# A change to a kernel

A Trainium2 kernel in raw Bass. Each change is traced through the code before it is run; then its result is given, and at the end why.

## The inputs

From the reference program:

~~~python
kernel_name = 'mk_conv_seq_d1_conv_nchw256_a8ae09'
_drawn_inputs = setup_inputs
def setup_inputs(seed: int = 0):
    np.random.seed(seed)
    _w = jnp.asarray
    def _rec_inputs():
        import jax
        import jax.numpy as jnp
        _gk = jax.random.key(seed)
        x = -0.000125 + 0.9999 * jax.random.normal(jax.random.fold_in(_gk, 1), (8, 256, 128, 128), jnp.float32)
        return x
    x = _rec_inputs()
    def _L0_conv_setup():
        import jax, jax.numpy as jnp
        import numpy as np
        M = 7
        EPS = 1e-08
        def _aniso_kernels(params):
            theta = jnp.arctan2(params[:, 0], params[:, 1]) / 2.0 + jnp.pi / 2.0
            lam1 = jnp.exp(params[:, 2])
            lam2 = 1.0 / (lam1 + EPS)
            lin = jnp.linspace(-(M // 2), M // 2, M, dtype=params.dtype)
            yy, xx = jnp.meshgrid(lin, lin, indexing='ij')
            cos_t = jnp.cos(theta)[:, None, None]
            sin_t = jnp.sin(theta)[:, None, None]
            x_rot = xx * cos_t + yy * sin_t
            y_rot = -xx * sin_t + yy * cos_t
            k = jnp.exp(-(x_rot ** 2 / (2.0 * lam1[:, None, None] ** 2) + y_rot ** 2 / (2.0 * lam2[:, None, None] ** 2)))
            return k / (k.sum(axis=(1, 2), keepdims=True) + EPS)
        key = jax.random.key(seed)
        ks = jax.random.split(key, 6)
        B, C, H, W = (8, 256, 128, 128)
        return {'x': jax.random.normal(ks[0], (B, C, H, W), dtype=jnp.float32), 'w1': jax.random.normal(ks[1], (M * M, 32), dtype=jnp.float32) * 0.1, 'b1': jnp.zeros((32,), dtype=jnp.float32), 'w2': jax.random.normal(ks[2], (32, 3), dtype=jnp.float32) * 0.1, 'b2': jnp.zeros((3,), dtype=jnp.float32), 'wr': jax.random.normal(ks[3], (256, 256), dtype=jnp.float32) * (1.0 / 16.0)}
    _L0_conv_all = _L0_conv_setup()
    _L0_conv_in = {k: v for k, v in _L0_conv_all.items() if k in ('w1', 'b1', 'w2', 'b2', 'wr', )}
    del _L0_conv_all
    return {
        "x": x,
        "L0_conv_w1": _L0_conv_in["w1"],
        "L0_conv_b1": _L0_conv_in["b1"],
        "L0_conv_w2": _L0_conv_in["w2"],
        "L0_conv_b2": _L0_conv_in["b2"],
        "L0_conv_wr": _L0_conv_in["wr"],
    }
def setup_inputs(seed=0):
    import zlib
    import numpy as np
    out = dict(_drawn_inputs(seed))
    spreads = {'L0_conv_b1': (0.0, 0.324), 'L0_conv_b2': (0.0, 0.1)}
    factors = {'L0_conv_w1': 4.141}
    for name, (base, spread) in spreads.items():
        noise = np.random.default_rng([zlib.crc32(name.encode()), seed]).standard_normal(out[name].shape)
        drawn = base * np.exp(spread * noise) if base else spread * noise
        out[name] = jnp.asarray(drawn.astype(out[name].dtype))
    for name, factor in factors.items():
        out[name] = (out[name] * factor).astype(out[name].dtype)
    return out
~~~

## The kernel

This version passes the check below. Parts that the changes do not touch are left out, as marked.

~~~python
from contextlib import ExitStack
import numpy as np
import concourse.bass as bass
from concourse import mybir
F32 = mybir.dt.float32
BF16 = mybir.dt.bfloat16
ALU = mybir.AluOpType
ACT = mybir.ActivationFunctionType
AX = mybir.AxisListType
P = 128
NB, C, H, W = 8, 256, 128, 128
KS = 7
R = 3
EPS = 1e-8
TH = 2.0 * np.pi / 128
CH = C // P
NR = 7
GROUPS = 16
TILES = 32
ROWS = H // TILES
XS = 4
OS = 3
QC = 16
HC = QC // 2
CHUNKS = C // QC
EARLY_FRONT = 4
EARLY_ROWS = 10
REPS = 6
KROWS = REPS * 2 * NR
PARTS = [(0, 0), (0, 1), (0, 2), (1, 0), (1, 1), (2, 0)]
CENTRE_PAIRS = 25
TERMS = [(0, 1, 0, 1, 1), (0, -1, 1, 1, 2), (0, 1, 0, 2, 3), (0, -1, 1, 2, 4), (0, 1, 0, 3, 5), (0, -1, 1, 3, 6),
# ... lines 33 to 37 left out
SCALES = [-1, 1, -2, 2]
def term_rounds():
    rounds, left = [], list(TERMS)
    while left:
        seen, now = set(), []
        for t in list(left):
            if t[0] not in seen:
                seen.add(t[0])
                now.append(t)
                left.remove(t)
        rounds.append(now)
    return rounds
ROUNDS = term_rounds()
def waves(sign):
    n = np.arange(P)
    s = np.where(n % 2 == 1, float(sign), 1.0)
    cols = [s]
    for q in range(1, R + 1):
        cols += [s * np.cos(TH * q * n), s * np.sin(TH * q * n)]
    return np.stack(cols, 1)
def wrapped():
    v = np.zeros((KS, NR, NR), complex)
    def wave(q, s):
        u = np.zeros(NR, complex)
        if q == 0:
            u[0] = 1
        else:
            u[2 * abs(q) - 1] = 1
            u[2 * abs(q)] = s * 1j * np.sign(q)
        return u
# ... lines 68 to 73 left out
CORNER_PAIRS = [(a, b) for a in range(R + 1, KS) for b in range(KS) if b != R]
def bf16_bits(a):
    bits = a.astype(np.float32).view(np.uint32).astype(np.uint64)
    return ((bits + 0x7FFF + ((bits >> 16) & 1)) >> 16).astype(np.uint16)
def bf16_parts(a):
    parts, rest = [], a.astype(np.float64)
    for _ in range(3):
        p = (bf16_bits(rest).astype(np.uint32) << 16).view(np.float32).astype(np.float64)
        parts.append(p)
        rest = rest - p
    return parts
def tables():
    low, nyq = waves(1), waves(-1)
    m, d = np.arange(P), np.arange(-R, R + 1)
    proj_n = np.zeros((P, 32))
    proj_n[:, 0:NR], proj_n[:, NR:2 * NR] = low, nyq
    proj_m = np.zeros((P, 32))
    proj_m[:, 0:NR] = nyq
    trig = np.stack([np.cos(TH * np.outer(d, m)), np.sin(TH * np.outer(d, m))], 1)
    xx, yy = np.zeros((P, 63)), np.zeros((P, 63))
    f = np.arange(49)
    xx[:, :49], yy[:, :49] = f % KS - R, f // KS - R
    xx[:KS, 49:56], yy[:KS, 49:56] = d[None, :], d[:, None]
    xx[:KS, 56:63], yy[:KS, 56:63] = d[:, None], d[None, :]
    v = wrapped()
    corner = np.zeros((49, len(CORNER_PAIRS), 49))
    for i, (a, b) in enumerate(CORNER_PAIRS):
        for aa, bb in ((a, b), (KS - 1 - a, KS - 1 - b)):
            t = np.einsum("rp,sq->pqrs", v[aa], v[bb]).real
            corner[:, i, :] += t.reshape(49, 49)
    e = [p.T for p in bf16_parts(nyq)]
    waves_n = np.zeros((REPS, 2, NR, P))
    waves_m = np.zeros((REPS, 2, NR, P))
    for i, (_, part) in enumerate(PARTS):
        waves_n[i, 0] = e[part]
        waves_m[i, 1] = e[part]
    waves_n, waves_m = waves_n.reshape(KROWS, P), waves_m.reshape(KROWS, P)
    f32 = lambda a: np.ascontiguousarray(a.astype(np.float32))
    bf = lambda a: np.ascontiguousarray(bf16_bits(a))
    return {
        "proj_n": f32(proj_n), "proj_m": f32(proj_m), "nyq_t": f32(nyq.T), "trig": f32(trig),
        "grid": f32(np.stack([xx, yy], 1)), "corner": f32(corner), "ident": f32(np.eye(P)),
        "ident_bf": bf(np.eye(P)), "waves_n": bf(waves_n), "waves_m": bf(waves_m),
    }
def build(nc, x, w1a, w1b, b1, w2, b2, wrt, tab, out):
    with ExitStack() as ctx:
        def sb(name, shape, dt=F32):
            return ctx.enter_context(nc.sbuf_tensor(name, shape, dt))
        def sem(name):
            return ctx.enter_context(nc.semaphore(name))
        zt = sb("zt", [P, H, C])
        xin = sb("xin", [P, XS, 1024])
        shared = sb("shared", [P, OS * 1024])
        xo = shared[:, :].rearrange("p (s f) -> p s f", s=OS)
        parts = [shared[:, i * 672:(i + 1) * 672].bitcast(BF16).rearrange("p (o k r) -> p o k r", o=QC, k=REPS)
                 for i in range(2)]
        spread = shared[0:KROWS, 1344:2368].bitcast(BF16).rearrange("p (o f) -> p o f", o=QC)
        rest = shared[:, 2368:2816].rearrange("p (s o r) -> p s o r", s=2, o=QC)
        beta = sb("beta", [P, 2 * NR, C])
        gd = sb("gd", [P, 2 * NR, C])
        dproj = sb("dproj", [P, NR, C])
        raw = sb("raw", [P, 2, 512])
        proj_n = sb("proj_n_sb", [P, 32])
        proj_m = sb("proj_m_sb", [P, 32])
        nyq_t = sb("nyq_t_sb", [NR, P])
        trig = sb("trig_sb", [KS, 2, P])
        grid = sb("grid_sb", [P, 2, 63])
        corner = sb("corner_sb", [49, len(CORNER_PAIRS), 49])
# ... lines 142 to 155 left out
        wt = sb("wt", [P, H])
# ... lines 157 to 159 left out
        taken = [0]
        def scratch(rows, n):
            taken[0] += n
            assert taken[0] <= NR * C
            return flat[0:rows, taken[0] - n:taken[0]]
# ... lines 165 to 175 left out
        ps = ctx.enter_context(nc.psum_tensor("ps", [P, 8, 512], F32))
        turned_parts = [ps[0:KROWS, 4 + i, :].bitcast(BF16).rearrange("p (o f) -> p o f", o=QC // 2) for i in range(2)]
        const_in = sem("const_in")
        const_set = sem("const_set")
        xin_in = [sem(f"xin_in{i}") for i in range(XS)]
        xres_in = [sem(f"xres_in{i}") for i in range(OS)]
        stored = [sem(f"stored{i}") for i in range(OS)]
        raw_mm, raw_sb, trn_mm, trn_sb = sem("raw_mm"), sem("raw_sb"), sem("trn_mm"), sem("trn_sb")
        z_mm, z_sb = sem("z_mm"), sem("z_sb")
        turn_mm, out_add = sem("turn_mm"), sem("out_add")
        wz_done = sem("wz_done")
        delta_done = sem("delta_done")
        gamma_done = sem("gamma_done")
        lead_set, rest_set, mid_set, low_set = sem("lead_set"), sem("rest_set"), sem("mid_set"), sem("low_set")
        split_mm, split_sb = sem("split_mm"), sem("split_sb")
# ... lines 191 to 200 left out
        kap_mm, kap_sb, init_mm, init_sb = sem("kap_mm"), sem("kap_sb"), sem("init_mm"), sem("init_sb")
        dve_step = sem("dve_step")
        shared_free = sem("shared_free")
        turn_read = sem("turn_read")
        dproj_free = sem("dproj_free")
        passed = sem("passed")
        consts = [(proj_n, tab["proj_n"]), (proj_m, tab["proj_m"]), (nyq_t, tab["nyq_t"]), (trig, tab["trig"]),
                  (grid, tab["grid"]), (corner, tab["corner"]), (ident, tab["ident"]),
                  (ident_bf, tab["ident_bf"].bitcast(BF16)), (waves_n, tab["waves_n"].bitcast(BF16)),
                  (waves_m, tab["waves_m"].bitcast(BF16)), (wrt_sb, wrt),
                  (w1a_sb, w1a), (w1b_sb, w1b), (b1_sb, b1), (w2_sb, w2), (b2_sb, b2)]
        CONST_READY = 16 * len(consts)
        TURNS = 2 * TILES
        slot_tiles = [len(range(s, TILES, OS)) for s in range(OS)]
        ring_tiles = 2 * TILES // XS
        def front_base(k):
            return k * (2 * GROUPS)
        block_ctx = ctx.enter_context(nc.Block())
        def own_wait(engine):
            engine.sem_inc(passed, 1)
        @block_ctx.sync
        def _(sp):
            for dst, src in consts:
                sp.dma_start(dst[:], src).then_inc(const_in, 16)
            def front_load(k, first):
                for u in range(TILES):
                    if u >= XS:
                        sp.wait_ge(raw_mm, front_base(k) + (u - XS) // 2 + 1)
                    elif not first:
                        sp.wait_ge(z_mm, k * TURNS - 2 * (XS - u) + 2)
                    sp.dma_start(xin[:, u % XS, :].rearrange("p (c m) -> p c m", c=8),
                                 x[k, 8 * u:8 * u + 8, :, :].rearrange("c n m -> n c m")).then_inc(xin_in[u % XS], 16)
            def mix_load(k):
                for t in range(TILES):
                    if t >= XS:
                        sp.wait_ge(z_mm, k * TURNS + 2 * (t - XS) + 2)
                    else:
                        sp.wait_ge(raw_mm, front_base(k) + (TILES + t - XS) // 2 + 1)
                    sp.dma_start(xin[:, t % XS, :].rearrange("p (h f) -> p h f", h=CH),
                                 x[k, :, ROWS * t:ROWS * (t + 1), :].rearrange("(h c) n m -> c h (n m)", h=CH))\
                      .then_inc(xin_in[t % XS], 16)
            front_load(0, True)
            mix_load(0)
            with sp.Fori(0, NB - 1) as k:
                front_load(k + 1, False)
                mix_load(k + 1)
        @block_ctx.gpsimd
        def _(pool):
            def store(k, t):
                pool.wait_ge(out_add, k * TURNS + 2 * t + 2)
                own_wait(pool)
                pool.dma_start(out[k, :, ROWS * t:ROWS * (t + 1), :].rearrange("(h c) n m -> c h (n m)", h=CH),
                               xo[:, t % OS, :].rearrange("p (h f) -> p h f", h=CH)).then_inc(stored[t % OS], 16)
            def turn_io(k):
                pool.wait_ge(corr_mm, (k + 1) * 2 * CHUNKS)
                for t in range(TILES):
                    if t >= OS:
                        pool.wait_ge(stored[t % OS], 16 * (k * slot_tiles[t % OS] + t // OS))
                    own_wait(pool)
                    pool.dma_start(xo[:, t % OS, :].rearrange("p (h f) -> p h f", h=CH),
                                   x[k, :, ROWS * t:ROWS * (t + 1), :].rearrange("(h c) n m -> c h (n m)", h=CH))\
                        .then_inc(xres_in[t % OS], 16)
                    if t >= 1:
                        store(k, t - 1)
                store(k, TILES - 1)
                for s in range(OS):
                    pool.wait_ge(stored[s], 16 * (k + 1) * slot_tiles[s])
                pool.sem_inc(shared_free, 1)
            pool.sem_inc(shared_free, 1)
            with pool.Fori(0, NB - 1) as k:
                turn_io(k)
            turn_io(NB - 1)
            for s in range(OS):
                pool.wait_ge(stored[s], 16 * NB * slot_tiles[s])
        @block_ctx.tensor
        def _(pe):
            mm = nc.tensor.matmul
            tr = nc.tensor.transpose
            def front_project(k, g):
                if g >= 1:
                    pe.wait_ge(raw_sb, front_base(k) + g)
                for j in range(4):
                    u = 2 * g + j // 2
                    if j % 2 == 0:
                        pe.wait_ge(xin_in[u % XS], 16 * (k * ring_tiles + u // XS + 1))
                    last = mm(ps[32 * j:32 * j + 32, 6, :], proj_n[:],
                              xin[:, u % XS, 512 * (j % 2):512 * (j % 2) + 512], start=True, stop=True)
                last.then_inc(raw_mm, 1)
            def front_turn(k, g):
                pe.wait_ge(raw_sb, front_base(k) + g + 1)
                if g >= 1:
                    pe.wait_ge(trn_sb, front_base(k) + g)
                for i in range(4):
                    last = tr(ps[:, 7, P * i:P * (i + 1)], raw[:, g % 2, P * i:P * (i + 1)], ident[:])
                last.then_inc(trn_mm, 1)
            def project_m(k):
                base = front_base(k) + GROUPS
                def turn(g):
                    pe.wait_ge(raw_sb, base + g + 1)
                    if g >= 2:
                        pe.wait_ge(trn_sb, base + g - 1)
                    for i in range(4):
                        last = tr(ps[:, g % 2, P * i:P * (i + 1)], raw[:, g % 2, i:512:4], ident[:])
                    last.then_inc(trn_mm, 1)
                pe.wait_ge(z_sb, (k + 1) * TURNS)
                pe.wait_ge(init_sb, (k + 1) * 4)
                for g in range(GROUPS):
                    if g >= 2:
                        pe.wait_ge(raw_sb, base + g - 1)
                    for j in range(4):
                        o = 16 * g + 4 * j
                        last = mm(ps[32 * j:32 * j + 32, 4 + g % 2, :], proj_m[:], zt[:, :, o:o + 4],
                                  start=True, stop=True)
                    last.then_inc(raw_mm, 1)
                    if g >= 1:
                        turn(g - 1)
                turn(GROUPS - 1)
            def corr(k, front_too):
                def split_turn(q, half):
                    if half == 0:
                        pe.wait_ge(low_set, k * CHUNKS + q + 1)
                    if q >= 1:
                        pe.wait_ge(split_sb, k * 2 * CHUNKS + 2 * q - 1 + half)
                    for o in range(HC):
                        last = tr(turned_parts[half][:, o, :],
                                  parts[q % 2][:, HC * half + o, :, :].rearrange("p k r -> p (k r)"), ident_bf[:])
                    last.then_inc(split_mm, 1)
                def add_up(q, half):
                    if q >= 1:
                        pe.wait_ge(corr_add, k * 2 * CHUNKS + 2 * q - 1 + half)
                    pe.wait_ge(split_sb, k * 2 * CHUNKS + 2 * q + half + 1)
                    for o in range(HC * half, HC * (half + 1)):
                        if o % 4 == 0:
                            mm(ps[:, o // 4, :], waves_m[:], spread[:, o:o + 4, :].rearrange("p o f -> p (o f)"),
                               start=True, stop=True)
                        last = mm(ps[:, o // 4, P * (o % 4):P * (o % 4 + 1)], spread[:, o, :], waves_n[:],
                                  start=False, stop=True, skip_group_check=True)
                    last.then_inc(corr_mm, 1)
                pe.wait_ge(trn_sb, front_base(k) + 2 * GROUPS)
                pe.wait_ge(turn_read, k + 1)
                for q in range(-1, CHUNKS):
                    g = EARLY_FRONT + q + 1
                    for half in range(2):
                        if q + 1 < CHUNKS:
                            split_turn(q + 1, half)
                        if q >= 0:
                            add_up(q, half)
                        if front_too and g < GROUPS:
                            (front_project, front_turn)[half](k + 1, g)
            def turn(k, t):
                for h in range(CH):
                    if t == 0:
                        if h == 0:
                            pe.wait_ge(corr_add, (k + 1) * 2 * CHUNKS)
                    else:
                        pe.wait_ge(out_add, k * TURNS + 2 * t - 1 + h)
                    for i in range(ROWS):
                        last = tr(ps[:, 2 + h, P * i:P * (i + 1)], zt[:, ROWS * t + i, P * h:P * (h + 1)], ident[:])
                    last.then_inc(turn_mm, 1)
            def mix(k, t):
                u = TILES + t
                pe.wait_ge(xin_in[u % XS], 16 * (k * ring_tiles + u // XS + 1))
                for pair in range(2):
                    if t >= 1:
                        pe.wait_ge(z_sb, k * TURNS + 2 * t - 1 + pair)
                    for i in range(2):
                        for h in range(CH):
                            row = 512 * h + P * (2 * pair + i)
                            last = mm(ps[:, pair, C * i:C * (i + 1)], xin[:, u % XS, row:row + P],
                                      wrt_sb[:, h, :], start=(h == 0), stop=(h == CH - 1))
                    last.then_inc(z_mm, 1)
            def small(k, t):
                if t == 0:
                    pe.wait_ge(trn_sb, front_base(k) + GROUPS)
                    for h in range(CH):
                        for r in range(NR):
                            last = mm(ps[:, 5, 49 * h + NR * r:49 * h + NR * (r + 1)], beta[:, r, P * h:P * (h + 1)],
                                      proj_n[:, 0:NR], start=True, stop=True)
                    last.then_inc(stat_mm, 1)
                if t < NR:
                    if t >= 1:
# ... lines 382 to 400 left out
                if t == 4:
# ... lines 402 to 404 left out
                    mm(ps[0:32, 5, 104:105], w1b_sb[:], cen[0:CENTRE_PAIRS - 1, :],
                       start=False, stop=True).then_inc(hid_mm, 1)
                if t == 5:
                    pe.wait_ge(hid_set, k + 1)
                    mm(ps[:, 5, 108:111], hid_rep, w2_sb[:], start=True, stop=False)
                    mm(ps[:, 5, 108:111], ones[0:1, :], b2_sb[:], start=False, stop=True).then_inc(par_mm, 1)
                if t == 9:
                    pe.wait_ge(kern_set, k + 1)
# ... lines 413 to 423 left out
                if t == 11:
                    pe.wait_ge(bmix_sb, (k + 1) * NR)
                    for h in range(CH):
                        for r in range(NR):
                            last = mm(ps[:, 7, 49 * h + NR * r:49 * h + NR * (r + 1)], gd[:, NR + r, P * h:P * (h + 1)],
                                      proj_m[:, 0:NR], start=True, stop=True)
                    last.then_inc(eps_mm, 1)
                if t == 12:
                    pe.wait_ge(eps_set, k + 1)
# ... lines 433 to 436 left out
                if 16 <= t < 20:
# ... lines 438 to 450 left out
                    if i >= 1:
                        pe.wait_ge(init_sb, 4 * k + i)
                    mm(ps[:, 7, 0:C * len(rows)], nyq_t[:], raw[0:NR, i % 2, 0:C * len(rows)],
                       start=True, stop=True).then_inc(init_mm, 1)
            pe.wait_ge(const_in, CONST_READY)
            pe.wait_ge(const_set, 2)
            for g in range(GROUPS):
                front_project(0, g)
                front_turn(0, g)
            for t in range(TILES):
                mix(0, t)
                small(0, t)
# ... lines 463 to 477 left out
        def _(act):
            def copy(o, i):
                return nc.scalar.activation(o, i, ACT.Copy)
            def group_to_sbuf(base, g, bank):
                act.wait_ge(raw_mm, base + g + 1)
                if g >= 2:
                    act.wait_ge(trn_mm, base + g - 1)
                copy(raw[:, g % 2, :], ps[:, bank, :]).then_inc(raw_sb, 1)
            def turned_group(base, g, bank, rows, dst):
                act.wait_ge(trn_mm, base + g + 1)
                copy(dst[:, :, 16 * g:16 * g + 16].rearrange("p r (j i) -> p r j i", j=4),
                     ps[:, bank, :].rearrange("p (i j r) -> p r j i", i=4, j=4)[:, 0:rows, :, :])\
                    .then_inc(trn_sb, 1)
            def front_group(k, g):
                group_to_sbuf(front_base(k), g, 6)
            def front_turned(k, g):
                turned_group(front_base(k), g, 7, 2 * NR, beta[:, :, :])
            def project_m(k):
                base = front_base(k) + GROUPS
                act.wait_ge(dproj_free, k + 1)
                for g in range(GROUPS):
                    group_to_sbuf(base, g, 4 + g % 2)
                    if g >= 1:
                        turned_group(base, g - 1, (g - 1) % 2, NR, dproj[:, :, :])
                turned_group(base, GROUPS - 1, (GROUPS - 1) % 2, NR, dproj[:, :, :])
            def corr(k, front_too):
                gv = gd[:, :, :].rearrange("p r o -> p o r")
                def lead(q):
                    if q >= 2:
                        act.wait_ge(split_mm, k * 2 * CHUNKS + 2 * q - 2)
                    src = gv[:, QC * q:QC * (q + 1), :].unsqueeze(2).broadcast_to([P, QC, 3, 2 * NR])
                    copy(parts[q % 2][:, :, 0:3, :], src).then_inc(lead_set, 1)
                def middle(q):
                    act.wait_ge(rest_set, k * CHUNKS + q + 1)
                    src = rest[:, q % 2, :, :].unsqueeze(2).broadcast_to([P, QC, 2, 2 * NR])
                    copy(parts[q % 2][:, :, 3:5, :], src).then_inc(mid_set, 1)
                def turned(q, half):
                    act.wait_ge(split_mm, k * 2 * CHUNKS + 2 * q + half + 1)
                    if q >= 1:
                        act.wait_ge(corr_mm, k * 2 * CHUNKS + 2 * q - 1 + half)
                    copy(spread[:, HC * half:HC * (half + 1), :], turned_parts[half]).then_inc(split_sb, 1)
                act.wait_ge(gamma_done, k + 1)
                act.wait_ge(delta_done, k + 1)
                act.wait_ge(shared_free, k + 1)
                lead(0)
                lead(1)
                middle(0)
                for q in range(-1, CHUNKS):
                    g = EARLY_FRONT + q + 1
                    if q + 1 < CHUNKS:
                        turned(q + 1, 0)
                    if front_too and EARLY_FRONT < g <= GROUPS:
                        front_turned(k + 1, g - 1)
                    if q + 2 < CHUNKS:
                        middle(q + 2)
                    if front_too and g < GROUPS:
                        front_group(k + 1, g)
                    if q + 1 < CHUNKS:
                        turned(q + 1, 1)
                    if q + 3 < CHUNKS:
                        lead(q + 3)
            def z_rows(k, t):
                for pair in range(2):
                    act.wait_ge(z_mm, k * TURNS + 2 * t + pair + 1)
                    n = ROWS * t + 2 * pair
                    copy(zt[:, n:n + 2, :], ps[:, pair, :].rearrange("p (n o) -> p n o", n=2)).then_inc(z_sb, 1)
            def small(k, t):
                if t < NR:
                    act.wait_ge(bturn_mm, k * NR + t + 1)
                    if t >= 2:
                        act.wait_ge(bmix_mm, k * NR + t - 1)
                    copy(raw[:, t % 2, 0:C], ps[:, 6, 0:C]).then_inc(bturn_sb, 1)
                if 1 <= t <= NR:
                    act.wait_ge(bmix_mm, k * NR + t)
                    copy(gd[:, NR + t - 1, :], ps[:, 4, 0:C]).then_inc(bmix_sb, 1)
                if t == 2:
                    act.wait_ge(stat_sq, k + 1)
                    nc.scalar.activation(mag, re, ACT.Sqrt).then_inc(mag_set, 1)
                if t == 5:
                    act.wait_ge(rsq_set, k + 1)
                    nc.scalar.activation(pc[:, 14:15], pc[:, 13:14], ACT.Sqrt).then_inc(rad_set, 1)
                if t == 6:
                    act.wait_ge(hsq_set, k + 1)
                    nc.scalar.activation(pc[:, 20:21], pc[:, 19:20], ACT.Sqrt).then_inc(half_set, 1)
                    nc.scalar.activation(pc[:, 27:28], pc[:, 2:3], ACT.Exp).then_inc(lam_set, 1)
                if t == 7:
                    act.wait_ge(expo_set, k + 1)
                    nc.scalar.activation(g4, g3, ACT.Exp, scale=-1.0).then_inc(exp_set, 1)
                if t == 10:
                    act.wait_ge(w_mm, k + 1)
                    copy(wt[:], ps[:, 5, 0:H]).then_inc(w_set, 1)
                if t == 12:
                    act.wait_ge(epst_mm, k + 1)
                    copy(eps_t, ps[0:49, 7, 128:384]).then_inc(epst_set, 1)
                if 16 <= t < 20:
                    i = t - 16
                    nr = len(range(2 * i, min(2 * i + 2, NR)))
                    act.wait_ge(kap_mm, 4 * k + i + 1)
                    if i >= 2:
                        act.wait_ge(init_mm, 4 * k + i - 1)
                    copy(raw[0:NR, i % 2, 0:C * nr], ps[0:NR, 6, 0:C * nr]).then_inc(kap_sb, 1)
                    act.wait_ge(init_mm, 4 * k + i + 1)
                    copy(gd[:, 2 * i:2 * i + nr, :], ps[:, 7, 0:C * nr].rearrange("p (r o) -> p r o", r=nr))\
                        .then_inc(init_sb, 1)
            for g in range(GROUPS):
                front_group(0, g)
                front_turned(0, g)
            for t in range(TILES):
                z_rows(0, t)
                small(0, t)
# ... lines 588 to 599 left out
        def _(dve):
# ... lines 601 to 603 left out
            def restart():
                dve.sem_clear(dve_step)
                step[0] = 0
            def mark(ins):
                step[0] += 1
                ins.then_inc(dve_step, 1)
            def settle():
                dve.wait_ge(dve_step, step[0])
            def link(ins):
                mark(ins)
                settle()
# ... lines 615 to 618 left out
            def col(i, j=None):
                return pc[:, i:(i + 1 if j is None else j)]
            def spectrum(k):
# ... lines 622 to 626 left out
                def grid_of(t, side):
                    a = t[:, :, 3:24].rearrange("p h (a b) -> p h a b", a=R)
                    return a[:, :, :, 4:7] if side > 0 else a[:, :, :, 2::-1]
# ... lines 630 to 642 left out
                settle()
                tt(re, re, im, ALU.add).then_inc(stat_sq, 1)
            def centre(k):
                dve.wait_ge(cen_mm, k + 1)
                cp(cen[:], ps[0:CENTRE_PAIRS, 5, 100:101]).then_inc(cen_set, 1)
            def hidden(k):
                dve.wait_ge(hid_mm, k + 1)
                link(ts(hid[:], ps[0:32, 5, 104:105], b1_sb[:], 0.0, ALU.add, ALU.max))
                ts(hid_rep, ones[:], hid[:], None, ALU.mult).then_inc(hid_set, 1)
            def direction(k):
# ... lines 653 to 661 left out
                link(tt(col(11, 13), col(9, 11), col(9, 11), ALU.mult))
                tt(col(13), col(11), col(12), ALU.add).then_inc(rsq_set, 1)
            def half_angle(k):
                dve.wait_ge(rad_set, k + 1)
                link(nc.vector.reciprocal(col(15), col(14)))
                link(ts(col(16, 18), col(9, 11), col(15), None, ALU.mult))
                link(stt(col(18), col(17), -1.0, col(17), ALU.mult, ALU.max))
                ts(col(19), col(18), 0.5, 0.5, ALU.mult, ALU.add).then_inc(hsq_set, 1)
# ... lines 670 to 699 left out
            def normalise(k):
                dve.wait_ge(exp_set, k + 1)
                link(nc.vector.tensor_reduce(col(34), g4[:, 0:49], AX.X, ALU.add))
                link(ts(col(35), col(34), EPS, None, ALU.add))
                link(nc.vector.reciprocal(col(36), col(35)))
                ts(kern, g4, col(36), None, ALU.mult).then_inc(kern_set, 1)
                dve.wait_ge(kern_set, k + 1)
            def corner_map(k):
                for i, (a, b) in enumerate(CORNER_PAIRS):
                    kv = kern[0:49, KS * a + b:KS * a + b + 1]
                    if i == 0:
                        link(ts(cmap, corner[:, 0, :], kv, None, ALU.mult))
                    elif i < len(CORNER_PAIRS) - 1:
                        link(stt(cmap, corner[:, i, :], kv, cmap, ALU.mult, ALU.add))
                    else:
                        stt(cmap, corner[:, i, :], kv, cmap, ALU.mult, ALU.add).then_inc(cmap_set, 1)
# ... lines 716 to 725 left out
            def eps_copy(k):
                dve.wait_ge(eps_mm, k + 1)
                cp(eps_sb, ps[:, 7, 0:98].rearrange("p (h f) -> p h f", h=CH)).then_inc(eps_set, 1)
            def multiply_rows(axis, src, dst_row, fresh):
                seen = set()
                for rnd in ROUNDS:
                    for row, s, part, j, p in rnd:
                        kv = kn[:, axis, SCALES.index(-s), 3 * part + j - 1:3 * part + j]
                        dst = gd[:, dst_row + row, :]
                        if fresh and row not in seen:
                            mark(ts(dst, src(p), kv, None, ALU.mult))
                        else:
                            mark(stt(dst, src(p), kv, dst, ALU.mult, ALU.add))
                        seen.add(row)
                    settle()
            def gamma(k):
                dve.wait_ge(init_sb, 4 * k + 4)
                multiply_rows(0, lambda p: gd[:, NR + p, :], 0, False)
                dve.sem_inc(gamma_done, 1)
            def delta(k):
                dve.wait_ge(trn_sb, front_base(k) + 2 * GROUPS)
                multiply_rows(1, lambda p: dproj[:, p, :], NR, True)
                dve.sem_inc(delta_done, 1)
                dve.sem_inc(dproj_free, 1)
            def weigh(k, g):
                dve.wait_ge(raw_mm, front_base(k) + GROUPS + g + 1)
                v = zt[:, :, 16 * g:16 * g + 16]
                mark(tt(v, v, wt[:].unsqueeze(2).broadcast_to([P, H, 16]), ALU.mult))
            def window(k):
                restart()
                dve.wait_ge(w_set, k + 1)
                for g in range(EARLY_ROWS):
                    weigh(k, g)
                delta(k)
            def corr(k):
                restart()
                def find_rest(q):
                    dve.wait_ge(lead_set, k * CHUNKS + q + 1)
                    if q >= 2:
                        dve.wait_ge(mid_set, k * CHUNKS + q - 1)
                        dve.wait_ge(low_set, k * CHUNKS + q - 1)
                    gv = gd[:, :, QC * q:QC * (q + 1)].rearrange("p r o -> p o r")
                    tt(rest[:, q % 2, :, :], gv, parts[q % 2][:, :, 0, :], ALU.subtract).then_inc(rest_set, 1)
                def low(q):
                    dve.wait_ge(rest_set, k * CHUNKS + q + 1)
                    dve.wait_ge(mid_set, k * CHUNKS + q + 1)
                    tt(parts[q % 2][:, :, 5, :], rest[:, q % 2, :, :], parts[q % 2][:, :, 3, :],
                       ALU.subtract).then_inc(low_set, 1)
                def add(q, half):
                    dve.wait_ge(corr_mm, (k * CHUNKS + q) * 2 + half + 1)
                    o = QC * q + HC * half
                    v = zt[:, :, o:o + HC].rearrange("p n o -> p o n")
                    tt(v, v, ps[:, 2 * half:2 * half + 2, :].rearrange("p b (o n) -> p (b o) n", n=H),
                       ALU.add).then_inc(corr_add, 1)
                find_rest(0)
                find_rest(1)
                low(0)
                for q in range(-1, CHUNKS):
                    if q >= 0:
                        if q >= EARLY_ROWS:
                            settle()
                        add(q, 0)
                    if EARLY_ROWS + q + 1 < GROUPS:
                        weigh(k, EARLY_ROWS + q + 1)
                    if q + 2 < CHUNKS:
                        low(q + 2)
                    if q >= 0:
                        add(q, 1)
                    if q + 3 < CHUNKS:
                        find_rest(q + 3)
            def out_rows(k, t):
                dve.wait_ge(xres_in[t % OS], 16 * (k * slot_tiles[t % OS] + t // OS + 1))
                for h in range(CH):
                    dve.wait_ge(turn_mm, k * TURNS + 2 * t + h + 1)
                    v = xo[:, t % OS, 512 * h:512 * (h + 1)]
                    tt(v, v, ps[:, 2 + h, :], ALU.add).then_inc(out_add, 1)
            def small(k, t):
                for at, work in ((1, spectrum), (3, centre), (4, hidden), (5, direction), (6, half_angle),
                                 (7, exponents), (8, normalise), (8, corner_map), (9, scale_tables),
                                 (11, eps_copy), (20, gamma)):
                    if t == at:
                        work(k)
# ... lines 808 to 825 left out
def kernel(x, L0_conv_w1, L0_conv_b1, L0_conv_w2, L0_conv_b2, L0_conv_wr):
# ... lines 827 to 842 left out
    aps = {n: nc.dram_tensor(f"in_{n}", a.shape, mybir.dt.from_np(a.dtype), kind="ExternalInput").ap()
           for n, a in arrays.items()}
    out = nc.dram_tensor("out", (NB, C, H, W), F32, kind="ExternalOutput").ap()
    own = {n: aps[n] for n in ("x", "w1a", "w1b", "b1", "w2", "b2", "wrt")}
    tab = {n: a for n, a in aps.items() if n not in own}
# ... lines 848 to 851 left out
~~~

## The check

Each version is built for the chip and then run in the instruction-level simulator with its race detector on. The run must end, and the outputs must be finite and agree with the reference within bounds. A version can fail by a data race, a semaphore race, a deadlock, NaN or inf, wrong values, a read of memory that it has not written, or a refusal by the build. The simulator fills memory that was never written with NaN and refuses most reads of bytes that still belong to an earlier tile.

## Change 1, to the kernel above

~~~diff
--- before.py
+++ after.py
@@ -15,7 +15,8 @@
 TH = 2.0 * np.pi / 128
 CH = C // P
 NR = 7
-GROUPS = 16
+FG = C // 32
+MG = C // 64
 TILES = 32
 ROWS = H // TILES
 XS = 4
@@ -23,8 +24,8 @@
 QC = 16
 HC = QC // 2
 CHUNKS = C // QC
-EARLY_FRONT = 4
-EARLY_ROWS = 10
+EARLY_FRONT = 2
+EARLY_ROWS = 8
 REPS = 6
 KROWS = REPS * 2 * NR
 PARTS = [(0, 0), (0, 1), (0, 2), (1, 0), (1, 1), (2, 0)]
@@ -85,10 +86,13 @@
 def tables():
     low, nyq = waves(1), waves(-1)
     m, d = np.arange(P), np.arange(-R, R + 1)
-    proj_n = np.zeros((P, 32))
-    proj_n[:, 0:NR], proj_n[:, NR:2 * NR] = low, nyq
-    proj_m = np.zeros((P, 32))
-    proj_m[:, 0:NR] = nyq
+    proj_n = np.zeros((2, P // 2, 2, 32))
+    both = np.concatenate([low, nyq], 1).reshape(P // 2, 2, 2 * NR)
+    for a in range(2):
+        proj_n[a, :, :, 16 * a:16 * a + 2 * NR] = both
+    proj_m = np.zeros((P, 4, 32))
+    for s in range(4):
+        proj_m[:, s, 8 * s:8 * s + NR] = nyq
     trig = np.stack([np.cos(TH * np.outer(d, m)), np.sin(TH * np.outer(d, m))], 1)
     xx, yy = np.zeros((P, 63)), np.zeros((P, 63))
     f = np.arange(49)
@@ -111,7 +115,7 @@
     f32 = lambda a: np.ascontiguousarray(a.astype(np.float32))
     bf = lambda a: np.ascontiguousarray(bf16_bits(a))
     return {
-        "proj_n": f32(proj_n), "proj_m": f32(proj_m), "nyq_t": f32(nyq.T), "trig": f32(trig),
+        "proj_n": f32(proj_n.reshape(P, 2, 32)), "proj_m": f32(proj_m), "low": f32(low), "nyq": f32(nyq), "nyq_t": f32(nyq.T), "trig": f32(trig),
         "grid": f32(np.stack([xx, yy], 1)), "corner": f32(corner), "ident": f32(np.eye(P)),
         "ident_bf": bf(np.eye(P)), "waves_n": bf(waves_n), "waves_m": bf(waves_m),
     }
@@ -133,8 +137,10 @@
         gd = sb("gd", [P, 2 * NR, C])
         dproj = sb("dproj", [P, NR, C])
         raw = sb("raw", [P, 2, 512])
-        proj_n = sb("proj_n_sb", [P, 32])
-        proj_m = sb("proj_m_sb", [P, 32])
+        proj_n = sb("proj_n_sb", [P, 2, 32])
+        proj_m = sb("proj_m_sb", [P, 4, 32])
+        low = sb("low_sb", [P, NR])
+        nyq = sb("nyq_sb", [P, NR])
         nyq_t = sb("nyq_t_sb", [NR, P])
         trig = sb("trig_sb", [KS, 2, P])
         grid = sb("grid_sb", [P, 2, 63])
@@ -180,6 +186,7 @@
         xin_in = [sem(f"xin_in{i}") for i in range(XS)]
         xres_in = [sem(f"xres_in{i}") for i in range(OS)]
         stored = [sem(f"stored{i}") for i in range(OS)]
+        xn_used = sem("xn_used")
         raw_mm, raw_sb, trn_mm, trn_sb = sem("raw_mm"), sem("raw_sb"), sem("trn_mm"), sem("trn_sb")
         z_mm, z_sb = sem("z_mm"), sem("z_sb")
         turn_mm, out_add = sem("turn_mm"), sem("out_add")
@@ -204,7 +211,8 @@
         turn_read = sem("turn_read")
         dproj_free = sem("dproj_free")
         passed = sem("passed")
-        consts = [(proj_n, tab["proj_n"]), (proj_m, tab["proj_m"]), (nyq_t, tab["nyq_t"]), (trig, tab["trig"]),
+        consts = [(proj_n, tab["proj_n"]), (proj_m, tab["proj_m"]), (low, tab["low"]), (nyq, tab["nyq"]),
+                  (nyq_t, tab["nyq_t"]), (trig, tab["trig"]),
                   (grid, tab["grid"]), (corner, tab["corner"]), (ident, tab["ident"]),
                   (ident_bf, tab["ident_bf"].bitcast(BF16)), (waves_n, tab["waves_n"].bitcast(BF16)),
                   (waves_m, tab["waves_m"].bitcast(BF16)), (wrt_sb, wrt),
@@ -214,7 +222,7 @@
         slot_tiles = [len(range(s, TILES, OS)) for s in range(OS)]
         ring_tiles = 2 * TILES // XS
         def front_base(k):
-            return k * (2 * GROUPS)
+            return k * (FG + MG)
         block_ctx = ctx.enter_context(nc.Block())
         def own_wait(engine):
             engine.sem_inc(passed, 1)
@@ -225,17 +233,18 @@
             def front_load(k, first):
                 for u in range(TILES):
                     if u >= XS:
-                        sp.wait_ge(raw_mm, front_base(k) + (u - XS) // 2 + 1)
+                        sp.wait_ge(xn_used, k * TILES + u - XS + 1)
                     elif not first:
                         sp.wait_ge(z_mm, k * TURNS - 2 * (XS - u) + 2)
-                    sp.dma_start(xin[:, u % XS, :].rearrange("p (c m) -> p c m", c=8),
-                                 x[k, 8 * u:8 * u + 8, :, :].rearrange("c n m -> n c m")).then_inc(xin_in[u % XS], 16)
+                    sp.dma_start(xin[:, u % XS, :].rearrange("(a p) (c f) -> a p c f", a=2, c=4),
+                                 x[k, 8 * u:8 * u + 8, :, :].rearrange("(a c) (p r) m -> a p c (r m)", a=2, r=2))\
+                      .then_inc(xin_in[u % XS], 16)
             def mix_load(k):
                 for t in range(TILES):
                     if t >= XS:
                         sp.wait_ge(z_mm, k * TURNS + 2 * (t - XS) + 2)
                     else:
-                        sp.wait_ge(raw_mm, front_base(k) + (TILES + t - XS) // 2 + 1)
+                        sp.wait_ge(xn_used, k * TILES + TILES + t - XS + 1)
                     sp.dma_start(xin[:, t % XS, :].rearrange("p (h f) -> p h f", h=CH),
                                  x[k, :, ROWS * t:ROWS * (t + 1), :].rearrange("(h c) n m -> c h (n m)", h=CH))\
                       .then_inc(xin_in[t % XS], 16)
@@ -276,16 +285,19 @@
         def _(pe):
             mm = nc.tensor.matmul
             tr = nc.tensor.transpose
-            def front_project(k, g):
-                if g >= 1:
+            def front_project(k, g, tiles=range(4)):
+                if g >= 1 and 0 in tiles:
                     pe.wait_ge(raw_sb, front_base(k) + g)
-                for j in range(4):
-                    u = 2 * g + j // 2
-                    if j % 2 == 0:
-                        pe.wait_ge(xin_in[u % XS], 16 * (k * ring_tiles + u // XS + 1))
-                    last = mm(ps[32 * j:32 * j + 32, 6, :], proj_n[:],
-                              xin[:, u % XS, 512 * (j % 2):512 * (j % 2) + 512], start=True, stop=True)
-                last.then_inc(raw_mm, 1)
+                for j in tiles:
+                    u = 4 * g + j
+                    pe.wait_ge(xin_in[u % XS], 16 * (k * ring_tiles + u // XS + 1))
+                    rows = xin[:, u % XS, :].rearrange("p (c r m) -> p r c m", c=4, r=2)
+                    for r in range(2):
+                        last = mm(ps[32 * j:32 * j + 32, 6, :], proj_n[:, r, :], rows[:, r, :, :],
+                                  start=(r == 0), stop=(r == 1))
+                    last.then_inc(xn_used, 1)
+                if 3 in tiles:
+                    pe.sem_inc(raw_mm, 1)
             def front_turn(k, g):
                 pe.wait_ge(raw_sb, front_base(k) + g + 1)
                 if g >= 1:
@@ -294,7 +306,7 @@
                     last = tr(ps[:, 7, P * i:P * (i + 1)], raw[:, g % 2, P * i:P * (i + 1)], ident[:])
                 last.then_inc(trn_mm, 1)
             def project_m(k):
-                base = front_base(k) + GROUPS
+                base = front_base(k) + FG
                 def turn(g):
                     pe.wait_ge(raw_sb, base + g + 1)
                     if g >= 2:
@@ -304,17 +316,18 @@
                     last.then_inc(trn_mm, 1)
                 pe.wait_ge(z_sb, (k + 1) * TURNS)
                 pe.wait_ge(init_sb, (k + 1) * 4)
-                for g in range(GROUPS):
+                for g in range(MG):
                     if g >= 2:
                         pe.wait_ge(raw_sb, base + g - 1)
-                    for j in range(4):
-                        o = 16 * g + 4 * j
-                        last = mm(ps[32 * j:32 * j + 32, 4 + g % 2, :], proj_m[:], zt[:, :, o:o + 4],
-                                  start=True, stop=True)
+                    for s in range(4):
+                        for j in range(4):
+                            o = 64 * g + 16 * j + 4 * s
+                            last = mm(ps[32 * j:32 * j + 32, 4 + g % 2, :], proj_m[:, s, :], zt[:, :, o:o + 4],
+                                      start=(s == 0), stop=(s == 3))
                     last.then_inc(raw_mm, 1)
                     if g >= 1:
                         turn(g - 1)
-                turn(GROUPS - 1)
+                turn(MG - 1)
             def corr(k, front_too):
                 def split_turn(q, half):
                     if half == 0:
@@ -336,17 +349,19 @@
                         last = mm(ps[:, o // 4, P * (o % 4):P * (o % 4 + 1)], spread[:, o, :], waves_n[:],
                                   start=False, stop=True, skip_group_check=True)
                     last.then_inc(corr_mm, 1)
-                pe.wait_ge(trn_sb, front_base(k) + 2 * GROUPS)
+                pe.wait_ge(trn_sb, front_base(k) + FG + MG)
                 pe.wait_ge(turn_read, k + 1)
                 for q in range(-1, CHUNKS):
-                    g = EARLY_FRONT + q + 1
+                    g, odd = EARLY_FRONT + (q + 1) // 2, (q + 1) % 2
                     for half in range(2):
                         if q + 1 < CHUNKS:
                             split_turn(q + 1, half)
                         if q >= 0:
                             add_up(q, half)
-                        if front_too and g < GROUPS:
-                            (front_project, front_turn)[half](k + 1, g)
+                        if front_too and g < FG and not odd:
+                            front_project(k + 1, g, (2 * half, 2 * half + 1))
+                        if front_too and g < FG and odd and half:
+                            front_turn(k + 1, g)
             def turn(k, t):
                 for h in range(CH):
                     if t == 0:
@@ -371,11 +386,11 @@
                     last.then_inc(z_mm, 1)
             def small(k, t):
                 if t == 0:
-                    pe.wait_ge(trn_sb, front_base(k) + GROUPS)
+                    pe.wait_ge(trn_sb, front_base(k) + FG)
                     for h in range(CH):
                         for r in range(NR):
                             last = mm(ps[:, 5, 49 * h + NR * r:49 * h + NR * (r + 1)], beta[:, r, P * h:P * (h + 1)],
-                                      proj_n[:, 0:NR], start=True, stop=True)
+                                      low[:], start=True, stop=True)
                     last.then_inc(stat_mm, 1)
                 if t < NR:
                     if t >= 1:
@@ -426,7 +441,7 @@
                     for h in range(CH):
                         for r in range(NR):
                             last = mm(ps[:, 7, 49 * h + NR * r:49 * h + NR * (r + 1)], gd[:, NR + r, P * h:P * (h + 1)],
-                                      proj_m[:, 0:NR], start=True, stop=True)
+                                      nyq[:], start=True, stop=True)
                     last.then_inc(eps_mm, 1)
                 if t == 12:
                     pe.wait_ge(eps_set, k + 1)
@@ -454,7 +469,7 @@
                        start=True, stop=True).then_inc(init_mm, 1)
             pe.wait_ge(const_in, CONST_READY)
             pe.wait_ge(const_set, 2)
-            for g in range(GROUPS):
+            for g in range(FG):
                 front_project(0, g)
                 front_turn(0, g)
             for t in range(TILES):
@@ -483,23 +498,23 @@
                 if g >= 2:
                     act.wait_ge(trn_mm, base + g - 1)
                 copy(raw[:, g % 2, :], ps[:, bank, :]).then_inc(raw_sb, 1)
-            def turned_group(base, g, bank, rows, dst):
+            def turned_group(base, g, bank, sets, rows, dst):
                 act.wait_ge(trn_mm, base + g + 1)
-                copy(dst[:, :, 16 * g:16 * g + 16].rearrange("p r (j i) -> p r j i", j=4),
-                     ps[:, bank, :].rearrange("p (i j r) -> p r j i", i=4, j=4)[:, 0:rows, :, :])\
+                copy(dst[:, :, 4 * sets * g:4 * sets * (g + 1)].rearrange("p r (j i) -> p r j i", j=sets),
+                     ps[:, bank, :].rearrange("p (i j r) -> p r j i", i=4, j=sets)[:, 0:rows, :, :])\
                     .then_inc(trn_sb, 1)
             def front_group(k, g):
                 group_to_sbuf(front_base(k), g, 6)
             def front_turned(k, g):
-                turned_group(front_base(k), g, 7, 2 * NR, beta[:, :, :])
+                turned_group(front_base(k), g, 7, 8, 2 * NR, beta[:, :, :])
             def project_m(k):
-                base = front_base(k) + GROUPS
+                base = front_base(k) + FG
                 act.wait_ge(dproj_free, k + 1)
-                for g in range(GROUPS):
+                for g in range(MG):
                     group_to_sbuf(base, g, 4 + g % 2)
                     if g >= 1:
-                        turned_group(base, g - 1, (g - 1) % 2, NR, dproj[:, :, :])
-                turned_group(base, GROUPS - 1, (GROUPS - 1) % 2, NR, dproj[:, :, :])
+                        turned_group(base, g - 1, (g - 1) % 2, 16, NR, dproj[:, :, :])
+                turned_group(base, MG - 1, (MG - 1) % 2, 16, NR, dproj[:, :, :])
             def corr(k, front_too):
                 gv = gd[:, :, :].rearrange("p r o -> p o r")
                 def lead(q):
@@ -523,14 +538,14 @@
                 lead(1)
                 middle(0)
                 for q in range(-1, CHUNKS):
-                    g = EARLY_FRONT + q + 1
+                    g, odd = EARLY_FRONT + (q + 1) // 2, (q + 1) % 2
                     if q + 1 < CHUNKS:
                         turned(q + 1, 0)
-                    if front_too and EARLY_FRONT < g <= GROUPS:
+                    if front_too and EARLY_FRONT < g <= FG and not odd:
                         front_turned(k + 1, g - 1)
                     if q + 2 < CHUNKS:
                         middle(q + 2)
-                    if front_too and g < GROUPS:
+                    if front_too and g < FG and odd:
                         front_group(k + 1, g)
                     if q + 1 < CHUNKS:
                         turned(q + 1, 1)
@@ -579,7 +594,7 @@
                     act.wait_ge(init_mm, 4 * k + i + 1)
                     copy(gd[:, 2 * i:2 * i + nr, :], ps[:, 7, 0:C * nr].rearrange("p (r o) -> p r o", r=nr))\
                         .then_inc(init_sb, 1)
-            for g in range(GROUPS):
+            for g in range(FG):
                 front_group(0, g)
                 front_turned(0, g)
             for t in range(TILES):
@@ -743,14 +758,14 @@
                 multiply_rows(0, lambda p: gd[:, NR + p, :], 0, False)
                 dve.sem_inc(gamma_done, 1)
             def delta(k):
-                dve.wait_ge(trn_sb, front_base(k) + 2 * GROUPS)
+                dve.wait_ge(trn_sb, front_base(k) + FG + MG)
                 multiply_rows(1, lambda p: dproj[:, p, :], NR, True)
                 dve.sem_inc(delta_done, 1)
                 dve.sem_inc(dproj_free, 1)
             def weigh(k, g):
-                dve.wait_ge(raw_mm, front_base(k) + GROUPS + g + 1)
-                v = zt[:, :, 16 * g:16 * g + 16]
-                mark(tt(v, v, wt[:].unsqueeze(2).broadcast_to([P, H, 16]), ALU.mult))
+                dve.wait_ge(raw_mm, front_base(k) + FG + g // (64 // QC) + 1)
+                v = zt[:, :, QC * g:QC * (g + 1)]
+                mark(tt(v, v, wt[:].unsqueeze(2).broadcast_to([P, H, QC]), ALU.mult))
             def window(k):
                 restart()
                 dve.wait_ge(w_set, k + 1)
@@ -785,7 +800,7 @@
                         if q >= EARLY_ROWS:
                             settle()
                         add(q, 0)
-                    if EARLY_ROWS + q + 1 < GROUPS:
+                    if EARLY_ROWS + q + 1 < CHUNKS:
                         weigh(k, EARLY_ROWS + q + 1)
                     if q + 2 < CHUNKS:
                         low(q + 2)
~~~

### Trace

1. Hunks in order.
- Constants: `GROUPS` becomes `FG` = 256/32 = 8 and `MG` = 256/64 = 4; `EARLY_FRONT` is 2, `EARLY_ROWS` is 8.
- Tables: `proj_n` becomes [128,2,32], `proj_m` [128,4,32]; new `low`, `nyq` [128,7].
- SBUF tensors for these; new semaphore `xn_used`; two more `consts`; `front_base(k)` = 12k.
- SP: waits on `xn_used`; the front load uses a new layout of `xin`.
- PE: `front_project` takes four tiles into bank 6 and ends in `pe.sem_inc(raw_mm, 1)`; `project_m` accumulates four `s` in banks 4/5; `corr` is re-paced; `small` uses `low`, `nyq`.
- ACT: `turned_group` gets `sets`; loops re-paced.
- DVE: `delta`, `weigh` and `corr` counts.

2. Tables. `both` reshaped to (64,2,14) puts n = 2p+r at [p,r]. `proj_n[a,p,r,16a:16a+14]` then sits on partition 64a+p. The two halves use output rows 0-13 and 16-29, with zeros elsewhere, so each half contributes only to its own rows. `low` and `nyq` are loaded through `consts` before use; `CONST_READY` is `16 * len(consts)` and follows the list. The added SBUF is 128+384+28+28 bytes plus padding; the total cannot be formed, since allocations are left out.

3. Front load. Source `(a c) (p r) m -> a p c (r m)` has extents 2,64,4,256; the destination has 2,64,4,256, so shapes agree. Partition 64a+p gets channel 8u+4a+c, rows 2p and 2p+1. Is the SBUF side addressable? After `rearrange`, dim 0 steps 64 partitions and dim 1 steps one partition. The Trainium skill's DMA page says that the DGE takes partitions from dim 0 only and that later whole-partition steps mis-address. The two dims together would form one run of 128, but nothing printed merges them; the source's a and p do not merge either (4 channels against 2 rows). This is a real hazard on the chip; the printed lines do not settle whether the simulator or the build's lowering reproduces it. It stays open as a second fault.

4. Values of the front projection, taking the intended layout. `rows[:, r, :, :]` is c by m, 512 columns, one bank. For tile j, r=0 starts and r=1 accumulates in quadrant j alone. Each first matmul clears only its own quadrant. After the transpose, column 32j+16a+row in block i is read as set 2j+a. Its channel is 32g+4(2j+a)+i = 8(4g+j)+4a+i, which matches the load.

5. `project_m`. For g=0: s=0 starts all four quadrants of bank 4, s=1,2 add, s=3 ends. The interleaved groups lie in different quadrants, which the PSUM page calls independent. Row 32j+8s+r holds o = 64g+16j+4s, and `sets`=16 reads set 4j+s at 4(4j+s); equal. g=3 covers channels 192-255. The last matmul (s=3, j=3) carries `raw_mm`; PE matmuls complete in order, so this increment covers all sixteen.

6. The front's completion signal. The lines are `last.then_inc(xn_used, 1)` per tile and then `if 3 in tiles: pe.sem_inc(raw_mm, 1)`. Before, `last.then_inc(raw_mm, 1)` rode on the matmul. Does something make PE wait for its own matmul before the bare increment? In `front_project(0, 0)`, u=0..3 wait only for `xin_in`; after j=3, r=1, no wait on `xn_used` or anything else precedes the increment. The PSUM page of the Trainium skill states that an increment on a sequencer instruction after a matmul can fire while the matmul is in flight.

7. The consumer is ACT: `act.wait_ge(raw_mm, base + g + 1)`, value 1 for g=0, then `copy(raw[:, g % 2, :], ps[:, bank, :])` with bank 6, all 128 partitions. It never waits on `xn_used`. `raw_mm` reaches 1 once the final matmul is dispatched, so partitions 96-127 of bank 6 may still be written while ACT reads them. No other edge exists at g=0. The same happens at g=7, after `front_project(0, 7)`. Contrast the DVE's `gamma`: `multiply_rows` ends in `settle()` before `sem_inc`, so that bare increment follows completion. In `front_project` no such line closes the question; bank 6 is an unordered PE write against an ACT read.

8. Does mixing increments of `raw_mm` confuse waits? For k=0 the front gives 8 and `project_m` gives 9..12. `project_m` waits `z_sb` of 64 and `init_sb`, long after the front's values. `corr` waits `trn_sb` >= 12, which implies that ACT has consumed all 12, before front increments for k+1 there. Counts are ordered; the fault is one of data.

9. `xn_used`. SP at u=4 waits 1, at u=31 waits 28 and in `mix_load` t=0 waits 29, t=3 waits 32: each is the last matmul reading that slot. For k=1, u=4 waits 33. These increments ride on matmuls, so slot reuse is ordered.

10. Pacing in `corr`. q=-1: PE projects g=2 in two halves; q=0: ACT copies g=2, PE turns it in half 1; q=1: ACT takes the turned g=2 and PE projects g=3. PE at q=0 half 1 issues `split_turn(1,1)` before `front_turn`, while ACT runs `front_group` before `turned(1,1)`, so no cycle appears. Last: q+1=10 projects g=7, 11 turns it, 12 has g=8 and copies it out. The calls for the first `EARLY_FRONT` groups of k+1 are in lines left out.

11. `weigh`. g//4 maps 16-channel chunks to 64-channel groups: g=7 waits FG+2, g=8 waits FG+3, g=15 waits FG+4. Window handles 0..7, settled in `delta`; `corr` handles 8 at q=-1 through 15 at q=6, and `settle()` begins at q=8 before the first such add. It holds.

12. Weighing. The certain missing edge is the bare `raw_mm` increment at the first front group: the simulator's race detector should flag ACT's read of bank 6 against the last matmul's write. The partition-split DMA destination is the rival, either as a refusal or as wrong data, but its treatment is not shown. The forecast is a data race on PSUM bank 6, met in `front_group(0, 0)`.

Verdict before the run: it fails with a data race (chance of passing: 15 in 100).

### Result

The version was refused by the build.

~~~text
AssertionError: Cannot rearrange SBTensorHandle or PSumTensorHandle across different partitions
  line 863, in kernel: build(nc, **own, tab=tab, out=out)
  line 229, in build: @block_ctx.sync
  line 251, in _: front_load(0, True)
  line 239, in front_load: sp.dma_start(xin[:, u % XS, :].rearrange("(a p) (c f) -> a p c f", a=2, c=4),
~~~

## Trying a fix

The build says that a tensor cannot be rearranged across different partitions. Step 3 of the trace found this: `"(a p) (c f) -> a p c f"` in `front_load` splits the 128 partitions of `xin`. The repair must write each half of 64 partitions by its own DMA, and count both in `xin_in`: 24 arrivals a slot per k. Step 6's bare `raw_mm` increment also needs a wait on `xn_used`.

~~~diff
--- before.py
+++ after.py
@@ -221,5 +221,5 @@
         TURNS = 2 * TILES
         slot_tiles = [len(range(s, TILES, OS)) for s in range(OS)]
-        ring_tiles = 2 * TILES // XS
+        ring_tiles = 3 * TILES // XS
         def front_base(k):
             return k * (FG + MG)
@@ -237,7 +237,9 @@
                     elif not first:
                         sp.wait_ge(z_mm, k * TURNS - 2 * (XS - u) + 2)
-                    sp.dma_start(xin[:, u % XS, :].rearrange("(a p) (c f) -> a p c f", a=2, c=4),
-                                 x[k, 8 * u:8 * u + 8, :, :].rearrange("(a c) (p r) m -> a p c (r m)", a=2, r=2))\
-                      .then_inc(xin_in[u % XS], 16)
+                    for a in range(2):
+                        sp.dma_start(xin[64 * a:64 * (a + 1), u % XS, :].rearrange("p (c f) -> p c f", c=4),
+                                     x[k, 8 * u + 4 * a:8 * u + 4 * (a + 1), :, :]
+                                     .rearrange("c (p r) m -> p c (r m)", r=2))\
+                          .then_inc(xin_in[u % XS], 16)
             def mix_load(k):
                 for t in range(TILES):
@@ -291,5 +293,5 @@
                 for j in tiles:
                     u = 4 * g + j
-                    pe.wait_ge(xin_in[u % XS], 16 * (k * ring_tiles + u // XS + 1))
+                    pe.wait_ge(xin_in[u % XS], 16 * (k * ring_tiles + 2 * (u // XS + 1)))
                     rows = xin[:, u % XS, :].rearrange("p (c r m) -> p r c m", c=4, r=2)
                     for r in range(2):
@@ -298,4 +300,5 @@
                     last.then_inc(xn_used, 1)
                 if 3 in tiles:
+                    pe.wait_ge(xn_used, k * TILES + 4 * g + 4)
                     pe.sem_inc(raw_mm, 1)
             def front_turn(k, g):
@@ -375,5 +378,5 @@
             def mix(k, t):
                 u = TILES + t
-                pe.wait_ge(xin_in[u % XS], 16 * (k * ring_tiles + u // XS + 1))
+                pe.wait_ge(xin_in[u % XS], 16 * (k * ring_tiles + TILES // XS + u // XS + 1))
                 for pair in range(2):
                     if t >= 1:
~~~

Each destination now keeps its partitions in dim 0, and its shape 64, 4, 256 equals the source's. A slot gets 8 front tiles of 32 and 8 mix tiles of 16 per k, 384 in all, which the waits follow. The new wait puts `raw_mm` behind the last matmul. Risks left are the four open accumulation groups in different quadrants in `project_m`, and calls in left-out lines; the tensors were already allocated when the build stopped. Chance of passing: 80 in 100.

The patched version passed the check.

The pass confirms that slicing the partitions per DMA cures the refusal and that the counts 24 and 384 fit the check; the patched version was not run on a chip. Both DMAs of a slot are still awaited together. The wait on `xn_used` was not tested alone; it holds PE's queue until its own matmuls end. ACT could wait on `xn_used` in `front_group` instead.

## Why change 1 failed

The deciding rule comes from the message: the partition dim of an `SBTensorHandle` or `PSumTensorHandle` may not be split by `rearrange`, even where the element counts agree; the DRAM side may be. Before the change, the front load's destination kept p whole and split only the free dimension.

The second fault falls under the PSUM page's rule in the Trainium skill: a sequencer increment after a matmul is no completion signal. Before the change, `last.then_inc(raw_mm, 1)` rode on the matmul.

On a chip. The build refuses this version, so no program exists and nothing reaches a chip.

The trace in hindsight. Step 3 reached the guilty line, cited the dim 0 rule and found that a and p do not merge, then left it open. Step 12 ranked it as a rival behind the race. The order was wrong: a refusal at build time comes before anything the race detector can report. What pointed to it before the run was `"(a p) (c f) -> a p c f"` itself, which splits the leading dim of an on-chip tensor, where the printed load and store operands beside it keep p whole. The DMA page's "Builds and runs" made the refusal less certain, but its advice to do the blocking with separate DMAs or on the DRAM side already condemned the form.

The second fault, in steps 6 and 7, rests on the PSUM page's rule about sequencer increments. Whether the detector would flag it was not run, so "certain" in step 12 claimed too much. The patched version does not have it: before the bare `pe.sem_inc(raw_mm, 1)`, PE waits on `xn_used`, which rides on the matmuls.

To carry over. When a change spreads data over parts of an on-chip tensor's partitions, check that no `rearrange` of that tensor divides the partition dim; slice the partitions instead, and where that adds DMAs, recount their semaphore in every wait. Rank such an operand fault ahead of any race, because the build meets it first.
